# A change to a kernel

A Trainium2 kernel in raw Bass for eight cores. Each change is traced through the code before it is run; then its result is given, and at the end why.

## The inputs

From the reference program:

~~~python
kernel_name = 'mk_decoder_preln_d1_seqx_r8_e34ec3'
~~~

The reference program's inputs, by name, type and shape, before any split over the cores:

~~~text
x: float32 [16, 128, 256]
ctx_512: float32 [16, 128, 64]
L0_attn_W_qkv: float32 [256, 3072]
L0_attn_W_out: float32 [2048, 256]
L0_attn_s: float32 [1, 8, 4]
L0_xattn_Wq: float32 [2048, 256]
L0_xattn_w_kc_q: float32 [16, 128, 192]
L0_xattn_w_kc_kv: float32 [16, 128, 64]
L0_xattn_W_qr: float32 [16, 192, 64]
L0_xattn_W_kr: float32 [16, 64, 64]
L0_xattn_Wo: float32 [256, 2048]
L0_ffn_router_w: float32 [8, 256]
L0_ffn_norm_w: float32 [256]
L0_ffn_gate_w: float32 [8, 256, 128]
L0_ffn_up_w: float32 [8, 256, 128]
L0_ffn_down_w: float32 [8, 128, 256]
~~~

## The kernel

This version passes the check below. Parts that the changes do not touch are left out, as marked.

~~~python
import numpy as np
import concourse.bass as bass
from concourse import mybir
from contextlib import ExitStack
F32 = mybir.dt.float32
F32R = mybir.dt.float32r
I32 = mybir.dt.int32
ALU = mybir.AluOpType
ACT = mybir.ActivationFunctionType
AX = mybir.AxisListType
NCORES = 8
BATCHES = 16
NB = BATCHES // NCORES
P = 128
D = 256
DC = D // P
HD = 64
# ... lines 18 to 20 left out
SU, CU = 4, 2
SELF = NB * SU
UNITS = SELF + NB * CU
NSTAGE = 6
# ... lines 25 to 64 stand in the diff
def decoder_layer(nc, x, ctx, wqkv, wout, sink, wqr_t, wkr_t, wkcq_t, wq, wkckv, wo_t, router, norm_w,
                  experts, ident, mask, rope, rope_c, tri, out):
    with ExitStack() as stack:
        def sb(name, shape, dt=F32):
            return stack.enter_context(nc.sbuf_tensor(name, shape, dt))
        def sem(name):
            return stack.enter_context(nc.semaphore(name))
        def bank(name):
            return stack.enter_context(nc.psum_tensor(name, [P, 512], F32))
        def over(name, shape, dt, host, skip):
# ... lines 75 to 81 stand in the diff
        wout_sb = [sb(f"wout_{x}", [P, 16, D], F32R) for x in ("hi", "lo")]
        wqr_sb = sb("wqr_sb", [96, 2, 16, HD])
# ... lines 84 to 93 left out
        mask_sb = sb("mask_sb", [P, P])
# ... lines 95 to 100 stand in the diff
        router_f = sb("router_f", [P, DC, 8])
        router_w = [sb(f"router_w_{x}", [P, DC, 8], F32R) for x in ("hi", "lo")]
        tri_sb = sb("tri_sb", [P, 8, 8])
        X = sb("X", [P, NB, D])
# ... lines 105 to 111 stand in the diff
        ln_rs = [sb(f"ln_rs{part}", [P, NB, 2]) for part in range(3)]
        ln_also = [sb(f"ln_also{part}", [P, NB]) for part in range(3)]
# ... lines 114 to 128 stand in the diff
        table_keeper = sb("table_keeper", [P, 1])
        neg_peak, row_sum, inv_sum = [sb(name, [P, 4, 8]) for name in ("neg_peak", "row_sum", "inv_sum")]
        probs_t = [sb(f"probs_t{j}", [P, 512]) for j in range(2)]
        head_out = [[sb(f"head_out{i}_{x}", [P, 4, P], F32R) for x in ("hi", "lo")] for i in range(2)]
# ... lines 133 to 147 left out
        y_ps = bank("y_ps")
        ld_x, ld_const, ld_ident, ld_ctx = sem("ld_x"), sem("ld_const"), sem("ld_ident"), sem("ld_ctx")
        ld_rope = sem("ld_rope")
        ld_stage = [sem(f"ld_stage{i}") for i in range(NSTAGE)]
        ld_wkcq = [sem(f"ld_wkcq{v}") for v in range(2)]
        ld_wq = [sem(f"ld_wq{half}") for half in range(2)]
# ... lines 154 to 165 stand in the diff
        inv_ready, normed, last_normed = [sem(x) for x in ("inv_ready", "normed", "last_normed")]
        p_turned, p_t0_ready, p_t1_ready = sem("p_turned"), sem("p_t0_ready"), sem("p_t1_ready")
        pv_done, o_hi, o_ready, o_used = sem("pv_done"), sem("o_hi"), sem("o_ready"), sem("o_used")
        g_done, g_out, b_done, b_out = sem("fold_g_done"), sem("fold_g_out"), sem("fold_b_done"), sem("fold_b_out")
# ... lines 170 to 178 left out
        hidden_first, hidden_ready = sem("hidden_first"), sem("hidden_ready")
        h_turned, h_t_hi, h_t_ready = sem("h_turned"), sem("h_t_hi"), sem("h_t_ready")
        down_done, y_added = sem("down_done"), sem("y_added")
# ... lines 182 to 196 stand in the diff
        def proj_bank(*item):
            return proj_ps[BANKS.index(item) % 2]
        def wait_turn_bank(pe, *item):
            i = TURNS.index(item) - 2
            if i < 0:
                return
# ... lines 203 to 212 stand in the diff
                pe.wait_ge(p_t1_ready, which + 1)
            elif kind == "kv":
                pe.wait_ge(kv_ready, which + 1)
            else:
                pe.wait_ge(h_t_ready, which + 1)
        def wait_proj_bank(pe, *item):
            i = BANKS.index(item) - 2
# ... lines 220 to 229 stand in the diff
                pe.wait_ge(free, which + 1)
        def hidden_there(i):
            return (hidden_first, i + 1) if i < 2 else (hidden_ready, i - 1)
        def gate_bank(i):
            return proj_bank("gate", i) if i % 2 == 0 else score_ps[0]
        def up_bank(i):
# ... lines 236 to 247 stand in the diff
            return n == 0 or last_of_batch(n - 1)
        def scaled_here(part, b):
            return part == 1 and b == 0
# ... lines 251 to 258 left out
        def nothing():
            pass
        block = stack.enter_context(nc.Block())
# ... lines 262 to 279 stand in the diff
            load_chunk(2, wqkv[:, 2])
            for k in range(3, NPROJ):
# ... lines 282 to 286 left out
            sp.dma_start(ctx_sb[:], ctx.rearrange("b l d -> l b d")).then_inc(ld_ctx, 16)
            sp.dma_start(rope_c_sb[:], rope_c).then_inc(ld_ctx, 16)
            for dst, src in ((router_sb, router), (norm_sb, norm_w), (tri_sb, tri)):
# ... lines 290 to 302 stand in the diff
            sp.dma_start(wkckv_sb[:], wkckv).then_inc(ld_wkckv, 16)
# ... lines 304 to 310 left out
        def _(pe):
            def turn(dst, src):
                return nc.tensor.transpose(dst, src, ident_sb[:])
            def accumulate(ps, pairs, start, stop, left_lo, between=nothing, right_lo=None):
                for i, (left, right) in enumerate(pairs):
                    nc.tensor.matmul(ps, left[0], right[0], start=start and i == 0, stop=False)
                    if right_lo is None:
                        nc.tensor.matmul(ps, left[0], right[1], start=False, stop=False)
                if right_lo is not None:
                    pe.wait_ge(*right_lo)
                    for left, right in pairs:
                        nc.tensor.matmul(ps, left[0], right[1], start=False, stop=False)
                between()
                pe.wait_ge(*left_lo)
                for i, (left, right) in enumerate(pairs):
                    last = nc.tensor.matmul(ps, left[1], right[0], start=False, stop=stop and i == len(pairs) - 1)
                return last
            def turn_norm(k):
                pe.wait_ge(xn_ready, k + 1)
                if k < 2 * NB:
                    wait_turn_bank(pe, "ln", k)
                else:
                    pe.wait_ge(x_added, k - NB + 1)
                ps = norm_bank(k)
# ... lines 335 to 373 stand in the diff
                if n:
# ... lines 375 to 501 left out
            def logits(b):
                pe.wait_ge(xn_t_ready, 2 * NB + b + 1)
                pe.wait_ge(rw_ready, 4)
                accumulate(y_ps[:, 0:8],
                           [([t[:, c, :] for t in xn_t[b]], [w[:, c, :] for w in router_w]) for c in range(DC)],
                           True, True, (xn_t_ready, 2 * NB + b + 1)).then_inc(logit_done, 1)
            def experts_gate(b, half):
                i, cols = 2 * b + half, slice(half * 512, (half + 1) * 512)
# ... lines 510 to 516 stand in the diff
                else:
# ... lines 518 to 541 left out
            def experts_out(b, half, between=nothing):
# ... lines 543 to 548 left out
                accumulate((pv_ps, y_ps)[b][:, 0:D],
# ... lines 550 to 589 stand in the diff
                    turn_norm(2)
                if n == 9:
                    weigh_values(7)
                if n in (6, 8, 9):
# ... lines 594 to 601 stand in the diff
                    project_out(n - 3)
# ... lines 603 to 643 left out
        def _(dve):
# ... lines 645 to 673 left out
            def also(part, seqs):
                nc.vector.tensor_scalar(ln_also[part][:, seqs], ln_rs[part][:, seqs, 0], ALSO_TIMES[part], None,
                                        ALU.mult).then_inc(scale_ready, 1)
            def first_norms():
# ... lines 678 to 683 left out
                for b in range(NB):
# ... lines 685 to 691 stand in the diff
                dve.wait_ge(o_used, (SU * (i + 1)) if i < NB else SELF + CU * (i - NB + 1))
                nc.vector.tensor_tensor(X[:, b, :], y_ps[:, 0:D], X[:, b, :], ALU.add).then_inc(x_added, 1)
# ... lines 694 to 719 left out
            def steps_of(chain, count):
# ... lines 721 to 757 stand in the diff
                    dve.wait_ge(p_turned, 2 * (n - 3))
                b = batch_of(n)
# ... lines 760 to 766 stand in the diff
                    for i in range(4):
                        h = 4 * half + i
# ... lines 769 to 775 stand in the diff
# ... lines 776 to 798 left out
            def take_heads(n):
                dve.wait_ge(o_hi, n + 1)
                hi, lo = head_out[n % 2]
                low_half(flat(lo), pv_ps[:], flat(hi)).then_inc(o_ready, 1)
            def fold_b_out(v):
# ... lines 804 to 811 stand in the diff
                nc.vector.tensor_copy(fold_a[:, :, 2 * t:2 * t + 2, :],
                                      proj_bank("a", t)[:].rearrange("p (c i k) -> p c i k", c=DC, i=2))\
                    .then_inc(a_out, 1)
            def fold_n_out(t):
                dve.wait_ge(n_hi, t + 1)
                hi, lo = [flat(w)[:, t * 512:(t + 1) * 512] for w in fold_n]
# ... lines 818 to 827 left out
            def router(b):
# ... lines 829 to 841 left out
                own = r_log[:, :, None].to_broadcast([P, 8, 8])
                nc.vector.tensor_tensor(r_gt[:], other, own, ALU.is_gt)
                yield from step(nc.vector.tensor_tensor(r_eq[:], other, own, ALU.is_equal))
# ... lines 845 to 851 stand in the diff
# ... lines 852 to 883 left out
            def take_hidden(b, half):
                dve.wait_ge(h_t_hi, 2 * b + half + 1)
                hi, lo = hidden_t[half]
# ... lines 887 to 891 left out
# ... lines 892 to 910 stand in the diff
                if n and n != 7:
# ... lines 912 to 925 stand in the diff
# ... lines 926 to 964 left out
        def _(act):
# ... lines 966 to 1007 stand in the diff
                nc.scalar.activation(k_t[b][:, 0, :], turn_bank("kv", b)[:, 0:P], ACT.Copy).then_inc(kv_ready, 1)
# ... lines 1009 to 1059 left out
            def router_exp(b):
                act.wait_ge(r_arg_ready, b + 1)
# ... lines 1062 to 1068 stand in the diff
                                     scale=ln_also[2][:, b:b + 1]).then_inc(gate_tanh, 1)
# ... lines 1070 to 1082 left out
            def take_hidden(b, half):
# ... lines 1084 to 1086 left out
                    act.wait_ge(down_done, i - 1)
# ... lines 1088 to 1113 stand in the diff
                    if n >= 2 and n not in (3, 7, 9):
                        take_weights(n - 2)
                    if n == 9:
                        take_heads(7)
                        fold_n_out(2)
                    if n == 7:
                        take_latent_queries(1)
# ... lines 1121 to 1130 stand in the diff
                    take_weights(n - 2, both=True)
                if n == 7:
# ... lines 1133 to 1140 stand in the diff
                    fold_a_out(2)
# ... lines 1142 to 1177 left out
        def _(pool):
            def normalise(n):
                for half in range(halves_of(n)):
                    pool.wait_ge(inv_ready, parts_done(n, half))
                    heads = heads_in(n, half)
                    if n == UNITS - 1 and half == 1:
                        heads = slice(4, 6)
                    count = heads.stop - heads.start
# ... lines 1186 to 1201 stand in the diff
                nc.gpsimd.tensor_tensor(lo, landing(k)[0], hi.bitcast(F32), ALU.subtract)\
                    .then_inc(split_lo(k)[0], 1)
# ... lines 1204 to 1211 left out
            def rotate_latents():
# ... lines 1213 to 1220 left out
                for side in range(2):
                    nc.gpsimd.tensor_tensor(latents[:, :, side, 0:half], ctx_cos[:, :, 0:half], ctx_sb[:, :, half:HD],
                                            ALU.add)
# ... lines 1224 to 1240 stand in the diff
                    rotate_latents()
# ... lines 1242 to 1250 left out
    rope = np.stack([np.stack([cos, cos], 1), np.stack([-sin, sin], 1)], 1)
# ... lines 1252 to 1265 left out
    wqkv = banks.reshape(DC, P, NPROJ, 512).transpose(1, 2, 0, 3).reshape(P, NPROJ, 1024)
    wout = L0_attn_W_out.reshape(4, 2, 4, HD, D).transpose(0, 2, 1, 3, 4).reshape(2048, D)
    sink = L0_attn_s.reshape(4, 2, 4).transpose(0, 2, 1).reshape(32)
    rope, rope_c = _rope_tables()
# ... lines 1270 to 1295 left out
    split = {"x", "ctx"}
# ... lines 1297 to 1307 left out
~~~

## The check

Each version is built for the chip and then run in the instruction-level simulator with its race detector on. The run must end, and the outputs must be finite and agree with the reference within bounds. A version can fail by a data race, a semaphore race, a deadlock, NaN or inf, wrong values, a read of memory that it has not written, or a refusal by the build. The simulator fills memory that was never written with NaN and refuses most reads of bytes that still belong to an earlier tile.

## Change 1, to the kernel above

~~~diff
--- before.py
+++ after.py
@@ -25,40 +25,28 @@
 ROOT_MAGIC = 0x5f3759df
 ALSO_TIMES = [HD ** -0.5, -1.0, 0.5]
 RSTEPS = 8
-WARM = (0, 0)
-PROJ = ["k", "q0", "q1", "q2", "q3", "v"]
+PROJ = ["k", "q0", "v", "q1", "q2", "q3"]
 ROPED = ["k", "q0", "q1", "q2", "q3"]
-NPROJ, NROPE = len(PROJ), len(ROPED)
-ROPE_BUF = {"k": 0, "q0": 1, "q1": 2, "q2": 0, "q3": 2}
-ROPE_BEFORE = {"k": 3 - NROPE, "q0": 1 - NROPE, "q1": 4 - NROPE, "q2": 0, "q3": 2}
+NPROJ = len(PROJ)
+FIRST_PIECES = [("k", 0), ("k", 1), ("q0", 0), ("q0", 1), ("v", 0)]
+UNIT_PIECES = {0: [("q1", 0), ("q1", 1), ("v", 1)], 1: [("q2", 0), ("q2", 1)], 2: [("q3", 0), ("q3", 1)]}
+PIECES = FIRST_PIECES + [piece for u in range(3) for piece in UNIT_PIECES[u]]
+PARTNER = [row ^ 1 for row in range(32)]
 SPLIT_OUT, SPLIT_FFN, NSPLIT = 6, 10, 16
 EXPERT_ORDER = [4, 5, 0, 1, 2, 3]
 OUT_STEP = {1: 0, 2: 1, 3: 2, 4: 3}
 EXPERT_STEP = {5: [0], 6: [1], 7: [2], 8: [3], 10: [4, 5]}
-def self_inputs(n):
-    b, u = divmod(n, SU)
-    own = lambda *what: [(b, w) for w in what]
-    next_ = lambda *what: [(b + 1, w) for w in what if b + 1 < NB]
-    if n >= SELF:
-        return [], [], []
-    return [(own("q2", "q3") if b == 0 else own("q2"), own("q2"), own("q1")),
-            (own("v") if b == 0 else own("q3", "v"), own("q3"), own("q2")),
-            (next_("k", "q0"), next_("k", "q0"), own("q3")),
-            (next_("q1"), next_("q1"), next_("k", "q0"))][u]
-TURNS = [("ln", 0), ("k", 0), ("q0", 0)]
-BANKS = [("proj", 0, s) for s in range(3)]
+TURNS = [("ln", 0), ("ln", 1), ("rope", 0), ("rs", 0)]
+BANKS = [("proj", *piece) for piece in FIRST_PIECES]
 MID = {3: [("b", 0)], 5: [("at", 1)], 6: [("a", 1)], 7: [("a", 3)], 8: [("n", 0)], 9: [("n", 2)]}
 EARLY = {5: [("a", 0)], 6: [("at", 3)]}
 LATE = {1: [("g", 0)], 2: [("g", 1)], 3: [("b", 1)], 4: [("at", 0)], 5: [("at", 2)], 6: [("a", 2)],
         7: [("cq", 0), ("cq", 1)], 8: [("n", 1)]}
 for _n in range(10):
-    _made, _, _turned = self_inputs(_n)
-    _qk = [(_w, _b) for _b, _w in _turned] + ([("ln", 1)] if _n == 1 else [])
-    _weights = [("p0", _n - 2), ("p1", _n - 2)] if _n >= 2 else []
-    TURNS += _weights + _qk if _n == 3 else _qk + _weights
+    TURNS += [("p0", _n - 2), ("p1", _n - 2)] if _n >= 2 else []
     TURNS += {5: [("kv", 0)], 7: [("ln", 2)], 8: [("kv", 1)]}.get(_n, [])
-    _banks = [("proj", _b, PROJ.index(_w)) for _b, _w in _made]
-    BANKS += _banks[:1] + MID.get(_n, []) + EARLY.get(_n, []) + _banks[1:] + LATE.get(_n, [])
+    BANKS += [("proj", *_piece) for _piece in UNIT_PIECES.get(_n, [])]
+    BANKS += MID.get(_n, []) + EARLY.get(_n, []) + LATE.get(_n, [])
 TURNS += [("p0", 8), ("p1", 8), ("ln", 3), ("p0", 9), ("p1", 9), ("p0", 10), ("p1", 10), ("p0", 11), ("p1", 11),
           ("h", 0), ("h", 1), ("h", 2), ("h", 3)]
 BANKS += [("n", 3), ("cq", 3), ("gate", 0), ("up", 0), ("gate", 2), ("up", 2)]
@@ -75,7 +63,8 @@
             return nc.alloc_sbuf_tensor_at(name, shape, dt, offset=nc.lookup_mloc(host).addr + skip)
         stage = [sb(f"stage{i}", [P, 1024]) for i in range(NSTAGE)]
         big_w = [sb(f"big_w_{x}", [P, 6144], F32R) for x in ("hi", "lo")]
-        wqkv_sb = [w[:].rearrange("p (s c n) -> p s c n", s=NPROJ, c=DC) for w in big_w]
+        q_both = over("q_both", [P, SU, NB, 4, P], F32, "big_w_hi", 0)
+        paired_w = over("paired_w", [P, len(ROPED), DC, 4, 2, HD // 2, 2], F32, "big_w_lo", 0)
         gate_sb = [w[:, 0:2048].rearrange("p (c n) -> p c n", c=DC) for w in big_w]
         up_sb = [w[:, 2048:4096].rearrange("p (c n) -> p c n", c=DC) for w in big_w]
         down_sb = [w[:, 4096:6144].rearrange("p (e n) -> p e n", e=8) for w in big_w]
@@ -95,6 +84,8 @@
         no_mask = sb("no_mask", [P, P])
         sink_sb = sb("sink_sb", [P, 32])
         rope_sb = sb("rope_sb", [P, 2, 2, 16])
+        rope_w = sb("rope_w", [P, 2, 2, 32, 2])
+        rope_t = sb("rope_t", [P, 2, P])
         rope_c_sb = sb("rope_c_sb", [P, 2, HD])
         router_sb = sb("router_sb", [P, DC, 8])
         norm_sb = sb("norm_sb", [P, DC])
@@ -105,7 +96,7 @@
         xn_both = sb("xn", [P, 2, D])
         xn = [xn_both[:, i, :] for i in range(2)]
         xn_t = [[sb(f"xn_t{i}_{x}", [P, DC, P], F32R) for x in ("hi", "lo")] for i in range(2)]
-        xn_whole = sb("xn_whole", [P, DC, P])
+        xn_whole = sb("xn_whole", [P, DC, NB, P])
         xn_tf = [over(f"xn_tf{i}", [P, DC, P], F32, f"xn_t{i}_hi", 0) for i in range(2)]
         ln_st = sb("ln_st", [P, 6, 6])
         ln_mv = sb("ln_mv", [P, 6, 2])
@@ -114,15 +105,17 @@
         ln_square = sb("ln_square", [P, NB])
         ln_both = sb("ln_both", [P, NB])
         root = [sb(f"root_{x}", [P, NB]) for x in ("var", "half", "guess", "fix")]
-        q_t = [sb(f"q_t{i}", [P, 4, P]) for i in range(2)]
-        k_t = [sb(f"k_t{i}", [P, SU, P]) for i in range(2)]
+        k_both = sb("k_both", [P, NB, SU, P])
+        k_t = [k_both[:, b] for b in range(NB)]
+        latent_q = [sb(f"latent_q{i}", [P, 4, P]) for i in range(2)]
+        scaled_rope = sb("scaled_rope", [P, 2, NB, P])
+        partner = [sb(f"partner{i}", [P, 2, NB, P]) for i in range(2)]
+        rs_wide = partner[0][:, 0]
         v_n = [sb(f"v_n{i}", [P, 8, HD]) for i in range(2)]
         ctx_sb = sb("ctx_sb", [P, NB, HD])
         ctx_cos = sb("ctx_cos", [P, NB, HD])
         latents = sb("latents", [P, NB, 2, HD])
-        roped = [sb(f"roped{i}", [P, 8, 4, 16]) for i in range(3)]
-        fold_b = [over("fold_b0", [P, 512], F32, "xn", 0), over("fold_b1", [P, 512], F32, "roped1", 0)]
-        rot = [sb(f"rot{i}", [P, 2, 8, 2, 16]) for i in range(2)]
+        fold_b = [over("fold_b0", [P, 512], F32, "xn", 0), sb("fold_b1", [P, 512])]
         rows = [sb(f"probs{i}", [P, 8, P + 2]) for i in range(4)]
         probs = [r[:, :, 0:P] for r in rows]
         gate_keeper = sb("gate_keeper", [P, 8])
@@ -154,12 +147,16 @@
         ld_wqr, ld_wkr, ld_wo, ld_wkckv = [sem(f"ld_{x}") for x in ("wqr", "wkr", "wo", "wkckv")]
         ld_ffn = sem("ld_ffn")
         stored = sem("stored")
-        w_hi, qkv_lo, wout_lo, expert_lo = [sem(f"w_{x}") for x in ("hi", "qkv_lo", "wout_lo", "expert_lo")]
+        w_hi, wout_lo, expert_lo = [sem(f"w_{x}") for x in ("hi", "wout_lo", "expert_lo")]
         x_added, stats, norm_step, scale_ready = [sem(x) for x in ("x_added", "stats", "norm_step", "scale_ready")]
         xn_ready, ln_turned, xn_t_hi, xn_t_ready = sem("xn_ready"), sem("ln_turned"), sem("xn_t_hi"), sem("xn_t_ready")
         projected, v_out = sem("projected"), sem("v_out")
-        plain_out, rot_done, roped_done, qk_turned = sem("plain_out"), sem("rot_done"), sem("roped_done"), sem("qk_turned")
-        k_ready, q_ready = sem("k_ready"), sem("q_ready")
+        rope_plain, rope_laid, rope_turned, rope_turned_out = [
+            sem(x) for x in ("rope_plain", "rope_laid", "rope_turned", "rope_turned_out")]
+        rs_ready, rs_turned, rope_scaled = sem("rs_ready"), sem("rs_turned"), sem("rope_scaled")
+        paired = sem("paired")
+        swapped, cos_done = sem("swapped"), sem("cos_done")
+        sin_done, roped = [[sem(f"{x}{b}") for b in range(NB)] for x in ("sin_done", "roped")]
         zeroed = sem("zeroed")
         sink_ready = sem("sink_ready")
         scored, peaked, exped = sem("scored"), sem("peaked"), sem("exped")
@@ -182,15 +179,13 @@
         def flat(t):
             return t[:].rearrange("p a b -> p (a b)")
         def landing(k):
-            return stage[k % NSTAGE][:], (ld_stage[k % NSTAGE], 16 * (k // NSTAGE + 1))
+            return stage[k % NSTAGE][:], (ld_stage[k % NSTAGE], 16 * (k // NSTAGE + 1 + (k % NSTAGE == 0)))
         def split_place(k):
             if SPLIT_OUT <= k < SPLIT_FFN:
                 return [flat(w)[:, (k - SPLIT_OUT) * 1024:(k - SPLIT_OUT + 1) * 1024] for w in wout_sb]
             k = k if k < SPLIT_OUT else EXPERT_ORDER[k - SPLIT_FFN]
             return [w[:, k * 1024:(k + 1) * 1024] for w in big_w]
         def split_lo(k):
-            if k < SPLIT_OUT:
-                return qkv_lo, k + 1
             return (wout_lo, k - SPLIT_OUT + 1) if k < SPLIT_FFN else (expert_lo, k - SPLIT_FFN + 1)
         def turn_bank(*item):
             return turn_ps[TURNS.index(item) % 2]
@@ -203,10 +198,10 @@
             kind, which = TURNS[i]
             if kind == "ln":
                 pe.wait_ge(xn_t_ready, which + 1)
-            elif kind == "k":
-                pe.wait_ge(k_ready, which + 1)
-            elif kind[0] == "q":
-                pe.wait_ge(q_ready, SU * which + int(kind[1]) + 1)
+            elif kind == "rope":
+                pe.wait_ge(rope_turned_out, 1)
+            elif kind == "rs":
+                pe.wait_ge(rope_scaled, 1)
             elif kind == "p0":
                 pe.wait_ge(p_t0_ready, which + 1)
             elif kind == "p1":
@@ -220,10 +215,11 @@
             if i < 0:
                 return
             kind, which = BANKS[i][0], BANKS[i][-1]
-            if kind == "proj" and PROJ[which] == "v":
-                pe.wait_ge(v_out, BANKS[i][1] + 1)
+            if kind == "proj" and BANKS[i][1] == "v":
+                pe.wait_ge(v_out, which + 1)
             elif kind == "proj":
-                pe.wait_ge(rot_done, NROPE * BANKS[i][1] + which + 1)
+                pe.wait_ge(swapped, roped_piece(BANKS[i][1], which) + 1)
+                pe.wait_ge(cos_done, roped_piece(BANKS[i][1], which) + 1)
             else:
                 free = {"g": g_out, "b": b_out, "at": at_out, "a": a_out, "n": n_out, "cq": cq_ready,
                         "gate": silu_ready, "up": up_read}[kind]
@@ -236,12 +232,19 @@
             return proj_bank("up", i) if i % 2 == 0 else score_ps[1]
         def latent_query_bank(i):
             return score_ps[0] if i == CU else proj_bank("cq", i)
-        def proj_scale(b, what):
-            return ln_also[0][:, b:b + 1] if what[0] == "q" else ln_rs[0][:, b, 0:1]
+        def pairings(what, half):
+            return half + 1 if what == "k" else ROPED.index(what) + 2
+        def roped_piece(what, half):
+            return 2 * ROPED.index(what) + half
+        def piece_number(what, which):
+            return PIECES.index((what, which)) + 1
+        def roped_into(what, half):
+            into = k_both if what == "k" else q_both[:, int(what[1])]
+            return into[:, :, 2 * half:2 * half + 2, :].rearrange("p b m t -> p m b t")
         def norm_bank(k):
             return turn_bank("ln", k)[:, 0:D] if k < 2 * NB else y_ps[:, D:2 * D]
         def queries_of(n):
-            return q_t[n % 2]
+            return q_both[:, n % SU, n // SU] if n < SELF else latent_q[n % 2]
         def last_of_batch(n):
             return n in (SU - 1, SELF - 1, SELF + CU - 1, UNITS - 1)
         def first_of_batch(n):
@@ -262,18 +265,21 @@
         @block.sync
         def _(sp):
             def load_chunk(k, src):
-                if k >= NSTAGE:
+                if NSTAGE <= k < NSTAGE + NPROJ:
+                    what = PROJ[k - NSTAGE]
+                    sp.wait_ge(*((projected, piece_number("v", 1)) if what == "v" else (paired, pairings(what, 1))))
+                elif k >= NSTAGE:
                     sp.wait_ge(*split_lo(k - NSTAGE))
-                    if k - NSTAGE < NPROJ:
-                        sp.wait_ge(projected, k - NSTAGE + 1)
                 place, (loaded, _) = landing(k)
                 sp.dma_start(place, src).then_inc(loaded, 16)
             def load_expert(i):
                 load_chunk(SPLIT_FFN + i, experts[:, EXPERT_ORDER[i]])
             sp.dma_start(X[:], x.rearrange("b s d -> s b d")).then_inc(ld_x, 16)
+            sp.dma_start(rope_sb[:], rope).then_inc(ld_rope, 16)
             sp.dma_start(ident_sb[:], ident).then_inc(ld_ident, 16)
-            load_chunk(0, wqkv[:, 0])
-            sp.dma_start(rope_sb[:], rope).then_inc(ld_rope, 16)
+            halves = [w.rearrange("p (c h n) -> p h c n", c=DC, h=2) for w in (landing(0)[0], wqkv[:, 0])]
+            for half in range(2):
+                sp.dma_start(halves[0][:, half], halves[1][:, half]).then_inc(ld_stage[0], 16)
             load_chunk(1, wqkv[:, 1])
             sp.dma_start(mask_sb[:], mask).then_inc(ld_const, 16)
             sp.dma_start(sink_sb[:], sink.partition_broadcast(P)).then_inc(ld_const, 16)
@@ -290,13 +296,12 @@
                 sp.dma_start(dst[:], src).then_inc(ld_ffn, 16)
             for k in range(3):
                 load_chunk(SPLIT_OUT + k, wout[:, k])
-            sp.wait_ge(projected, NPROJ + PROJ.index("q0") + 1)
+            sp.wait_ge(projected, piece_number("q3", 1))
             sp.dma_start(wq_sb[:, 0:8], wq[:, 0:8]).then_inc(ld_wq[0], 16)
             load_chunk(SPLIT_OUT + 3, wout[:, 3])
             sp.wait_ge(g_done, 2)
             sp.dma_start(wo_sb[:], wo_t).then_inc(ld_wo, 16)
             load_expert(0)
-            sp.wait_ge(projected, NPROJ + PROJ.index("q2") + 1)
             sp.dma_start(wq_sb[:, 8:16], wq[:, 8:16]).then_inc(ld_wq[1], 16)
             load_expert(1)
             sp.wait_ge(b_done, 2)
@@ -335,39 +340,52 @@
                 for c in range(DC):
                     last = turn(ps[:, c * P:(c + 1) * P], xn[k % 2][:, c * P:(c + 1) * P])
                 last.then_inc(ln_turned, 1)
-            def project(b, what):
+            def turn_rope():
+                pe.wait_ge(rope_laid, 2)
+                wait_turn_bank(pe, "rope", 0)
+                for x in range(2):
+                    last = turn(turn_bank("rope", 0)[:, x * P:(x + 1) * P],
+                                rope_w[:, x].rearrange("p j e a -> p (j e a)"))
+                last.then_inc(rope_turned, 1)
+            def turn_scales():
+                pe.wait_ge(rs_ready, 1)
+                wait_turn_bank(pe, "rs", 0)
+                for b in range(NB):
+                    last = turn(turn_bank("rs", 0)[:, b * P:(b + 1) * P], rs_wide[:, b, :])
+                last.then_inc(rs_turned, 1)
+            def project(what, half, between=nothing):
                 seq = PROJ.index(what)
-                wait_proj_bank(pe, "proj", b, seq)
-                if b == 0:
-                    pe.wait_ge(xn_t_ready, 1)
-                    place, loaded = landing(seq)
-                    pe.wait_ge(*loaded)
-                    chunk = place.rearrange("p (c n) -> p c n", c=DC)
+                wait_proj_bank(pe, "proj", what, half)
+                pe.wait_ge(paired, pairings(what, half))
+                chunk = paired_w[:, ROPED.index(what)].rearrange("p c m j e a -> p c m (j e a)")
+                for m in range(2):
                     for c in range(DC):
-                        last = nc.tensor.matmul(proj_bank("proj", b, seq)[:], xn_whole[:, c, :], chunk[:, c, :],
+                        last = nc.tensor.matmul(proj_bank("proj", what, half)[:, m * NB * P:(m + 1) * NB * P],
+                                                chunk[:, c, 2 * half + m],
+                                                xn_whole[:, c].rearrange("p b t -> p (b t)"),
                                                 start=c == 0, stop=c == DC - 1)
-                    last.then_inc(projected, 1)
-                    return
-                if seq == 0:
-                    pe.wait_ge(xn_t_hi, b)
-                pe.wait_ge(w_hi, seq + 1)
-                accumulate(proj_bank("proj", b, seq)[:],
-                           [([t[:, c, :] for t in xn_t[b]], [w[:, seq, c, :] for w in wqkv_sb]) for c in range(DC)],
-                           True, True, (xn_t_ready, b + 1), right_lo=split_lo(seq)).then_inc(projected, 1)
-            def turn_qk(b, what):
-                pe.wait_ge(roped_done, b * NROPE + ROPED.index(what) + 1)
-                wait_turn_bank(pe, what, b)
-                ps = turn_bank(what, b)
-                src = roped[ROPE_BUF[what]][:].rearrange("p a b c -> p (a b c)")
-                for m in range(4):
-                    last = turn(ps[:, m * P:(m + 1) * P], src[:, m * P:(m + 1) * P])
-                last.then_inc(qk_turned, 1)
+                    if m == 0:
+                        between()
+                last.then_inc(projected, 1)
+            def project_values(b):
+                seq = PROJ.index("v")
+                wait_proj_bank(pe, "proj", "v", b)
+                place, loaded = landing(seq)
+                pe.wait_ge(*loaded)
+                chunk = place.rearrange("p (c n) -> p c n", c=DC)
+                for c in range(DC):
+                    last = nc.tensor.matmul(proj_bank("proj", "v", b)[:], xn_whole[:, c, b, :], chunk[:, c, :],
+                                            start=c == 0, stop=c == DC - 1)
+                last.then_inc(projected, 1)
+            def make(what, which):
+                if what == "v":
+                    project_values(which)
+                else:
+                    project(what, which)
             def scores(n):
                 b, u = batch_of(n), n % SU if n < SELF else 0
                 if n < SELF:
-                    pe.wait_ge(q_ready, n + 1)
-                    if u == 0:
-                        pe.wait_ge(k_ready, b + 1)
+                    pe.wait_ge(roped[b], roped_piece(f"q{u}", 1) + 1)
                 else:
                     pe.wait_ge(cq_ready, n - SELF + 1)
                     pe.wait_ge(kv_ready, b + 1)
@@ -510,7 +528,7 @@
                 if i == 0:
                     pe.wait_ge(expert_lo, 4)
                 if half == 0:
-                    pe.wait_ge(xn_t_hi, NB + b)
+                    pe.wait_ge(xn_t_hi, b + 1)
                     wait_proj_bank(pe, "gate", i)
                 elif b == 0:
                     pe.wait_ge(peaked, 2 * UNITS)
@@ -550,40 +568,28 @@
                            [([t[:, e, :] for t in hidden_t[half]], [w[:, 4 * half + e, :] for w in down_sb])
                             for e in range(4)],
                            half == 0, half == 1, (h_t_ready, 2 * b + half + 1), between).then_inc(down_done, 1)
-            def keep_busy(count):
-                for _ in range(count):
-                    nc.tensor.matmul(y_ps[:, 0:P], no_mask[:], no_mask[:], start=True, stop=True)
-            pe.wait_ge(zeroed, 1)
-            keep_busy(WARM[0])
             pe.wait_ge(ld_ident, 16)
-            turn_norm(0)
-            keep_busy(WARM[1])
-            project(0, "k")
-            project(0, "q0")
-            turn_qk(0, "k")
-            project(0, "q1")
-            turn_qk(0, "q0")
+            for b in range(NB):
+                turn_norm(b)
+            turn_rope()
+            pe.wait_ge(xn_t_ready, NB)
+            for what, which in FIRST_PIECES:
+                if (what, which) == ("k", 0):
+                    project(what, which, turn_scales)
+                else:
+                    make(what, which)
             for n in range(10):
-                made, _, turned = self_inputs(n)
                 scores(n)
                 if n == 8:
                     project_out(4)
-                for b, what in turned if n != 3 else ():
-                    turn_qk(b, what)
-                if n == 1:
-                    turn_norm(1)
                 if n >= 3:
                     weigh_values(n - 3)
-                for b, what in made[:1] if n != 3 else ():
-                    project(b, what)
+                for what, which in UNIT_PIECES.get(n, []):
+                    make(what, which)
                 if n >= 2:
                     turn_weights(n - 2, MID.get(n, ()) if n < 9 else ())
                 if n == 9:
                     fold_outputs(2)
-                for b, what in turned if n == 3 else ():
-                    turn_qk(b, what)
-                for b, what in made if n == 3 else ():
-                    project(b, what)
                 for piece, i in EARLY.get(n, ()):
                     fill[piece](i)
                 if n == 7:
@@ -594,8 +600,6 @@
                     project_out(n - 3)
                 if n == 8:
                     turn_latents(1)
-                for b, what in made[1:]:
-                    project(b, what)
                 for piece, i in LATE.get(n, ()):
                     fill[piece](i)
                 if n in (3, 4, 5):
@@ -685,7 +689,7 @@
                     center_tokens(b, b)
                 yield from then(nc.vector.tensor_scalar(root[0][:], ln_mv[:, 0:NB, 1], LN_EPS, None, ALU.add))
                 yield from inverse_root(ln_rs[0][:, :, 0], NB)
-                also(0, slice(0, NB))
+                nc.vector.tensor_copy(rs_wide, ln_rs[0][:, :, 0:1].to_broadcast([P, NB, P])).then_inc(rs_ready, 1)
             def residual_and_norm(i):
                 b, part = i % NB, 1 + i // NB
                 k = NB + i
@@ -721,37 +725,40 @@
                 return [lambda: next(chain, None)] * count
             def low_half(dst, whole, hi):
                 return nc.vector.tensor_tensor(dst, whole, hi.bitcast(F32), ALU.subtract)
-            def split(k):
-                dve.wait_ge(w_hi, k + 1)
-                hi, lo = split_place(k)
-                low_half(lo, landing(k)[0], hi).then_inc(split_lo(k)[0], 1)
             def take_tokens(k, hi_too=False):
                 hi, lo = xn_t[k % 2]
                 if hi_too:
                     dve.wait_ge(ln_turned, k + 1)
                     nc.vector.tensor_copy(flat(hi), norm_bank(k)).then_inc(xn_t_hi, 1)
-                dve.wait_ge(xn_t_hi, k if k < NB else k - NB)
+                dve.wait_ge(xn_t_hi, k - 2 * NB + 1)
                 low_half(flat(lo), norm_bank(k), flat(hi)).then_inc(xn_t_ready, 1)
-            def rotate(b, what):
-                r, seq = ROPED.index(what), PROJ.index(what)
-                i = b * NROPE + r
-                src = proj_bank("proj", b, seq)[:].rearrange("p (h t a d) -> p h t a d", t=2, a=2, d=16)[:, :, :, 0, :]
-                dve.wait_ge(plain_out, i + 1)
+            def scale_rope():
+                dve.wait_ge(rope_turned_out, 1)
+                dve.wait_ge(rs_turned, 1)
+                scales = turn_bank("rs", 0)[:, 0:NB * P].rearrange("p (b t) -> p b t", b=NB)
+                nc.vector.tensor_tensor(scaled_rope[:], scales[:, None].to_broadcast([P, 2, NB, P]),
+                                        rope_t[:, :, None].to_broadcast([P, 2, NB, P]), ALU.mult)\
+                    .then_inc(rope_scaled, 1)
+            def rope_piece(what, half):
+                i = roped_piece(what, half)
+                bank = proj_bank("proj", what, half)[:].rearrange("p (m b t) -> p m b t", m=2, b=NB)
+                swap, into = partner[i % 2], roped_into(what, half)
+                dve.wait_ge(projected, piece_number(what, half))
+                if i == 0:
+                    dve.wait_ge(rope_scaled, 1)
                 if i >= 2:
-                    dve.wait_ge(roped_done, i - 1)
-                for x in range(2):
-                    last = nc.vector.scalar_tensor_tensor(
-                        out=rot[i % 2][:, x], in0=src, scalar=proj_scale(b, what),
-                        in1=rope_sb[:, x][:, None].to_broadcast([P, 8, 2, 16]), op0=ALU.mult, op1=ALU.mult)
-                last.then_inc(rot_done, 1)
-            def add_rotated(b, what):
-                i = b * NROPE + ROPED.index(what)
-                dve.wait_ge(rot_done, i + 1)
-                dst = roped[ROPE_BUF[what]][:].rearrange("p h (t a) d -> p h t a d", a=2)[:, :, :, 0, :]
-                for t in range(2):
-                    last = nc.vector.tensor_tensor(dst[:, :, t, :], rot[i % 2][:, 0, :, t, :],
-                                                   rot[i % 2][:, 1, :, 1 - t, :], ALU.add)
-                last.then_inc(roped_done, 1)
+                    for b in range(NB):
+                        dve.wait_ge(roped[b], i - 1)
+                nc.vector.stream_shuffle(swap[:], bank, PARTNER).then_inc(swapped, 1)
+                nc.vector.tensor_tensor(into, bank, scaled_rope[:, 0][:, None].to_broadcast([P, 2, NB, P]), ALU.mult)\
+                    .then_inc(cos_done, 1)
+                dve.wait_ge(swapped, i + 1)
+                nc.vector.tensor_tensor(swap[:, :, 0], swap[:, :, 0],
+                                        scaled_rope[:, 1, 0][:, None].to_broadcast([P, 2, P]), ALU.mult)\
+                    .then_inc(sin_done[0], 1)
+                dve.wait_ge(cos_done, i + 1)
+                dve.wait_ge(sin_done[0], i + 1)
+                nc.vector.tensor_tensor(into[:, :, 0], into[:, :, 0], swap[:, :, 0], ALU.add).then_inc(roped[0], 1)
             def peaks(n, others=(), middle=()):
                 buf, u, masked = n % 4, n % SU, n < SELF
                 if n >= 4:
@@ -760,7 +767,7 @@
                 if masked:
                     dve.wait_ge(sink_ready, SU)
                 elif not scaled_here(1, b):
-                    dve.wait_ge(scale_ready, b + 2)
+                    dve.wait_ge(scale_ready, b + 1)
                 for half in range(2):
                     dve.wait_ge(scored, 2 * n + half + 1)
                     nc.vector.memset(gate_keeper[:, 2 * buf + half:2 * buf + half + 1], 0.0)
@@ -769,7 +776,7 @@
                         last = nc.vector.tensor_tensor_reduce(
                             out=rows[buf][:, h, 1:P + 1], in0=score_ps[half][:, i * P:(i + 1) * P],
                             in1=(mask_sb if masked else no_mask)[:],
-                            scale=-1.0 if masked or scaled_here(1, b) else ln_also[1][:, b:b + 1],
+                            scale=-HD ** -0.5 if masked else -1.0 if scaled_here(1, b) else ln_also[1][:, b:b + 1],
                             scalar=rows[buf][:, h, P + 1:P + 2] if masked else -MASKED,
                             op0=ALU.add, op1=ALU.min, accum_out=neg_peak[:, buf, h:h + 1])
                         if i == 3:
@@ -804,8 +811,6 @@
                 dve.wait_ge(b_done, v + 1)
                 if v == 0:
                     dve.wait_ge(ln_turned, NB)
-                else:
-                    dve.wait_ge(qk_turned, NROPE + ROPED.index("q0") + 1)
                 nc.vector.tensor_copy(fold_b[v][:], proj_bank("b", v)[:]).then_inc(b_out, 1)
             def fold_a_out(t):
                 dve.wait_ge(a_done, t + 1)
@@ -845,7 +850,7 @@
                 yield from step(nc.vector.tensor_tensor(r_eq[:], r_eq[:], tri_sb[:], ALU.mult))
                 yield from step(nc.vector.tensor_tensor(r_gt[:], r_gt[:], r_eq[:], ALU.add))
                 yield from step(nc.vector.reduce_sum(r_rank[:], r_gt[:], AX.X))
-                dve.wait_ge(scale_ready, NB + b + 2)
+                dve.wait_ge(scale_ready, NB + b + 1)
                 nc.vector.tensor_scalar(r_arg[:], r_log[:], r_max[:], ln_both[:, b:b + 1], ALU.subtract, ALU.mult)\
                     .then_inc(r_arg_ready, 1)
                 yield
@@ -892,19 +897,13 @@
             dve.wait_ge(zeroed, 1)
             dve.wait_ge(ld_x, 16)
             weave(first_norms())
-            dve.wait_ge(ld_rope, 16)
-            split(0)
-            rotate(0, "k")
-            add_rotated(0, "k")
-            rotate(0, "q0")
-            add_rotated(0, "q0")
-            split(1)
-            rotate(0, "q1")
-            split(2)
+            scale_rope()
+            for what, half in FIRST_PIECES:
+                if what != "v":
+                    rope_piece(what, half)
             dve.wait_ge(ld_const, 16 * 2)
             fold_out = {"b": fold_b_out, "a": fold_a_out, "n": fold_n_out}
             for n in range(10):
-                _, rotated, _ = self_inputs(n)
                 peaks(n, middle=[lambda: take_heads(6)] if n == 9 else ())
                 if n >= 4 and n not in (7, 9):
                     take_heads(n - 3)
@@ -912,14 +911,11 @@
                     inverse_sums(n - 1)
                 if n == 3:
                     take_heads(0)
-                if n == 1:
-                    take_tokens(1)
+                for what, half in UNIT_PIECES.get(n, []):
+                    if what != "v":
+                        rope_piece(what, half)
                 if n >= 2 and n not in (3, 7, 9):
                     take_weights(n - 2)
-                for b, what in rotated:
-                    rotate(b, what)
-                if n < 3:
-                    split(3 + n)
                 if n == 3:
                     router_weights()
                 if n == 9:
@@ -966,42 +962,31 @@
             def split(k):
                 place, loaded = landing(k)
                 act.wait_ge(*loaded)
-                if k >= SPLIT_FFN:
-                    act.wait_ge(projected, NB * NPROJ)
+                if k >= SPLIT_FFN and EXPERT_ORDER[k - SPLIT_FFN] < SU:
+                    act.wait_ge(scored, 2 * (SU + EXPERT_ORDER[k - SPLIT_FFN] + 1))
                 nc.scalar.activation(split_place(k)[0], place, ACT.Copy).then_inc(w_hi, 1)
             def take_tokens(k):
                 act.wait_ge(ln_turned, k + 1)
-                if k == 0 or NB <= k < 2 * NB:
-                    nc.scalar.activation(flat(xn_tf[k % 2] if k else xn_whole), norm_bank(k), ACT.Copy)\
+                if k < 2 * NB:
+                    nc.scalar.activation(xn_tf[k % 2][:] if k >= NB else xn_whole[:, :, k, :],
+                                         norm_bank(k).rearrange("p (c t) -> p c t", c=DC), ACT.Copy)\
                         .then_inc(xn_t_ready, 1)
                 else:
                     nc.scalar.activation(flat(xn_t[k % 2][0]), norm_bank(k), ACT.Copy)\
                         .then_inc(xn_t_hi, 1)
-            def take_plain(b, what):
-                seq = PROJ.index(what)
-                act.wait_ge(projected, b * NPROJ + seq + 1)
-                act.wait_ge(scale_ready, 1)
-                ps = proj_bank("proj", b, seq)
-                scale = proj_scale(b, what)
-                if what == "v":
-                    nc.scalar.activation(v_n[b][:].rearrange("p a b -> p (a b)"), ps[:], ACT.Copy, scale=scale)\
-                        .then_inc(v_out, 1)
-                    return
-                if b * NROPE + ROPE_BEFORE[what] >= 0:
-                    act.wait_ge(qk_turned, b * NROPE + ROPE_BEFORE[what] + 1)
-                dst = roped[ROPE_BUF[what]][:].rearrange("p h (t a) d -> p h t a d", a=2)[:, :, :, 1, :]
-                src = ps[:].rearrange("p (h t a d) -> p h t a d", t=2, a=2, d=16)[:, :, :, 1, :]
-                nc.scalar.activation(dst, src, ACT.Copy, scale=scale).then_inc(plain_out, 1)
-            def take_qk(b, what):
-                act.wait_ge(qk_turned, b * NROPE + ROPED.index(what) + 1)
-                ps = turn_bank(what, b)
-                if what == "k":
-                    nc.scalar.activation(flat(k_t[b]), ps[:], ACT.Copy).then_inc(k_ready, 1)
-                else:
-                    n = b * SU + int(what[1])
-                    if n >= 2:
-                        act.wait_ge(scored, 2 * n - 2)
-                    nc.scalar.activation(flat(q_t[n % 2]), ps[:], ACT.Copy).then_inc(q_ready, 1)
+            def pair_dims(what, halves=(slice(0, 4),)):
+                place, (loaded, count) = landing(PROJ.index(what))
+                for half, heads in enumerate(halves):
+                    act.wait_ge(loaded, count if half == len(halves) - 1 else 16)
+                    for c in range(DC) if len(halves) == 2 else (slice(0, DC),):
+                        src = place.rearrange("p (c m j a e) -> p c m j e a", c=DC, m=4, j=2, a=2)[:, c, heads]
+                        last = nc.scalar.activation(paired_w[:, ROPED.index(what), c, heads], src, ACT.Copy)
+                    last.then_inc(paired, 1)
+            def take_values(b):
+                act.wait_ge(projected, piece_number("v", b))
+                act.wait_ge(rs_ready, 1)
+                nc.scalar.activation(v_n[b][:].rearrange("p a b -> p (a b)"), proj_bank("proj", "v", b)[:], ACT.Copy,
+                                     scale=ln_rs[0][:, b, 0:1]).then_inc(v_out, 1)
             def take_latents(b):
                 act.wait_ge(kv_turned, b + 1)
                 act.wait_ge(scored, 2 * SU * (b + 1))
@@ -1062,7 +1047,7 @@
                 nc.scalar.activation(r_exp[:], r_arg[:], ACT.Exp).then_inc(r_exped, 1)
             def gate_tanhs(b, half):
                 act.wait_ge(gate_done, 2 * b + half + 1)
-                act.wait_ge(scale_ready, NB + b + 2)
+                act.wait_ge(scale_ready, NB + b + 1)
                 if b:
                     act.wait_ge(silu_ready, 2 * b + half - 1)
                 nc.scalar.activation(gate_t[half], gate_bank(2 * b + half)[:], ACT.Tanh,
@@ -1088,26 +1073,21 @@
                 nc.scalar.activation(flat(hidden_t[half][0]), turn_bank("h", i)[:], ACT.Copy).then_inc(h_t_hi, 1)
             act.wait_ge(zeroed, 1)
             nc.scalar.activation(table_keeper[:], no_mask[:, 0:1], ACT.Exp)
-            take_tokens(0)
-            split(0)
-            take_plain(0, "k")
-            split(1)
-            take_plain(0, "q0")
-            take_qk(0, "k")
-            split(2)
-            take_plain(0, "q1")
-            take_qk(0, "q0")
-            split(3)
+            for k in range(NB):
+                take_tokens(k)
+            act.wait_ge(rope_turned, 1)
+            nc.scalar.activation(flat(rope_t), turn_bank("rope", 0)[:, 0:2 * P], ACT.Copy).then_inc(rope_turned_out, 1)
+            pair_dims("k", (slice(0, 2), slice(2, 4)))
+            pair_dims("q0")
+            take_values(0)
+            pair_dims("q1")
             fold_out = {"g": fold_g_out, "at": fold_at_out, "n": fold_n_out}
             for n in range(10):
-                made, _, turned = self_inputs(n)
                 def between():
-                    for b, what in turned if n == 3 else ():
-                        take_qk(b, what)
-                    for b, what in made[:1]:
-                        take_plain(b, what)
-                    if n in (0, 1):
-                        split(4 + n)
+                    if n == 0:
+                        take_values(1)
+                    if n < 2:
+                        pair_dims(f"q{n + 2}")
                     for piece, i in MID.get(n, ()):
                         if piece == "at":
                             fold_at_out(i)
@@ -1121,10 +1101,6 @@
                     for piece, i in EARLY.get(n, ()):
                         if piece == "at":
                             fold_at_out(i)
-                for b, what in turned if n != 3 else ():
-                    take_qk(b, what)
-                if n == 1:
-                    take_tokens(1)
                 if n >= 3:
                     take_heads(n - 3)
                 if n in (3, 7, 9):
@@ -1133,8 +1109,6 @@
                     take_tokens(2)
                     take_latent_queries(0)
                 exponentials(n, between)
-                for b, what in made[1:]:
-                    take_plain(b, what)
                 if n in (5, 8):
                     take_latents(n // 8)
                 if n == 6:
@@ -1186,16 +1160,18 @@
                     nc.gpsimd.tensor_tensor(probs[n % 4][:, heads, :], probs[n % 4][:, heads, :],
                                             inv_sum[:, n % 4, heads][:, :, None].to_broadcast([P, count, P]), ALU.mult)\
                         .then_inc(normed, 1)
-            def add_rotated(b, what):
-                i = b * NROPE + ROPED.index(what)
-                pool.wait_ge(rot_done, i + 1)
-                dst = roped[ROPE_BUF[what]][:].rearrange("p h (t a) d -> p h t a d", a=2)[:, :, :, 0, :]
-                for t in range(2):
-                    last = nc.gpsimd.tensor_tensor(dst[:, :, t, :], rot[i % 2][:, 0, :, t, :],
-                                                   rot[i % 2][:, 1, :, 1 - t, :], ALU.add)
-                last.then_inc(roped_done, 1)
+            def rope_piece(what, half):
+                i = roped_piece(what, half)
+                swap, into = partner[i % 2], roped_into(what, half)
+                pool.wait_ge(swapped, i + 1)
+                nc.gpsimd.tensor_tensor(swap[:, :, 1], swap[:, :, 1],
+                                        scaled_rope[:, 1, 1][:, None].to_broadcast([P, 2, P]), ALU.mult)\
+                    .then_inc(sin_done[1], 1)
+                pool.wait_ge(cos_done, i + 1)
+                pool.wait_ge(sin_done[1], i + 1)
+                nc.gpsimd.tensor_tensor(into[:, :, 1], into[:, :, 1], swap[:, :, 1], ALU.add).then_inc(roped[1], 1)
             def split(k):
-                pool.wait_ge(w_hi, k + 1)
+                pool.wait_ge(w_hi, k - SPLIT_OUT + 1)
                 if k >= SPLIT_FFN and EXPERT_ORDER[k - SPLIT_FFN] < 4:
                     pool.wait_ge(at_done, 4)
                 hi, lo = split_place(k)
@@ -1224,17 +1200,26 @@
                     last = nc.gpsimd.tensor_tensor(latents[:, :, side, half:HD], ctx_cos[:, :, half:HD],
                                                    ctx_sb[:, :, 0:half], ALU.add)
                 last.then_inc(kv_copied, 1)
+            for x in range(2):
+                nc.gpsimd.memset(rope_w[:, x], 1.0 - x).then_inc(rope_plain, 1)
             nc.gpsimd.memset(no_mask[:], 0.0).then_inc(zeroed, 1)
+            pool.wait_ge(rope_plain, 2)
+            pool.wait_ge(ld_rope, 16)
+            for a in range(2):
+                nc.gpsimd.tensor_copy(rope_w[:, :, :, 0:16, a],
+                                      rope_sb[:, :, 1 - a][:, :, None].to_broadcast([P, 2, 2, 16])).then_inc(rope_laid, 1)
             pool.wait_ge(ld_const, 16 * 2)
             for u in range(SU):
                 place_sinks(u)
-            pool.wait_ge(roped_done, 2)
-            add_rotated(0, "q1")
+            for what, half in FIRST_PIECES:
+                if what != "v":
+                    rope_piece(what, half)
             for n in range(12):
                 if n:
                     normalise(n - 1)
-                for b, what in self_inputs(n)[1]:
-                    add_rotated(b, what)
+                for what, half in UNIT_PIECES.get(n, []):
+                    if what != "v":
+                        rope_piece(what, half)
                 if n in OUT_STEP:
                     split(SPLIT_OUT + OUT_STEP[n])
                 if n == 4:
~~~

### Trace

**1. The diff, hunk by hunk.**
- Constants: PROJ becomes k, q0, v, q1, q2, q3. PIECES, UNIT_PIECES and PARTNER are new, and TURNS and BANKS are rebuilt.
- Overlays: `q_both` on `big_w_hi`, `paired_w` on `big_w_lo`.
- Buffers: `rope_w`, `rope_t`, `scaled_rope`, `partner`, `k_both`, `latent_q` and a real `fold_b1` are added. `roped`, `rot` and `q_t` go, and `xn_whole` gains a batch dimension.
- Semaphores: `qkv_lo`, `plain_out`, `rot_done`, `k_ready` and others go. `rope_*`, `rs_*`, `paired`, `swapped`, `cos_done` and per-batch `sin_done` and `roped` come.
- `landing`: stage 0 counts gain 16. Bank waits are rewritten.
- SP: rope loads earlier, chunk 0 loads as two DMAs on `ld_stage[0]`, and later chunks wait on `paired` or `projected`.
- PE: `turn_rope`, `turn_scales`, `project` and `project_values`; `keep_busy` is removed.
- DVE: `scale_rope`, `rope_piece`, shifted `scale_ready` thresholds, and a -HD**-0.5 scale in `peaks`.
- ACT: `pair_dims`, `take_values`, and a `scored` wait before expert splits.
- Pool: `rope_w` is built, `rope_piece` added, `w_hi` offset by SPLIT_OUT.

**2. Overlay sizes.** `q_both` has 4·2·4·128 = 4096 words and `paired_w` has 5·2·4·2·32·2 = 5120. Both fit in 6144. Named SBUF growth is rope_w 1, rope_t 1, xn_whole 1, scaled_rope 2, partner 4 and fold_b1 2 KiB, less roped 6 and rot 4 KiB: 1 KiB net. The total cannot be formed from the printed lines.

**3. Do expert weights overwrite live queries?** Expert chunks 4 and 5 go to hi columns 4096 to 6143, beyond `q_both`. Chunk e below 4 covers exactly `q_both[:, e]`. ACT waits for `scored` ≥ 2·(4+e+1). For e=0 that is 10, which unit 4 (the second batch's q0) reaches; for e=3 it is 16, unit 7. Closed by `act.wait_ge(scored, ...)`.

On the lo side, chunk 4 covers `paired_w` for q3. SP issues `load_expert(0)` only after `sp.wait_ge(projected, piece_number("q3", 1))`, which is 12. Landing, ACT hi and Pool lo follow it through semaphores, so no matmul still reads that region.

**4. Turn banks.** `("rope",0)` has index 2 and waits on ln 0. `("rs",0)` has index 3 and waits on ln 1. `("p0",0)` waits for `rope_turned_out` 1, and `("p1",0)` for `rope_scaled` 1. Each names the last reader of its bank, so the banks close.

**5. Startup cycle?** DVE's first shuffle waits for `rope_scaled`, which needs `rs_turned`. PE issues `turn_scales` inside the first `project`, after m=0, needing only `rs_ready` and the token copies. PE then finishes m=1 and increments `projected`. (k,1) uses the other bank. (q0,0) needs `swapped` 1 and `cos_done` 1, which DVE gives after piece (k,0). No cycle appears. The m=1 start flag clears bank bits, but the m=0 group has already ended; the Trainium skill's PSUM page says that data stays.

**6. Projection order.** PIECES is k0, k1, q00, q01, v0, q10, q11, v1, q20, q21, q30, q31. PE makes them in this order, and numbers run from 1 to 12. Piece (q1,0) takes the bank of (q0,1), roped piece 3, and waits for `swapped` and `cos_done` 4. (q1,1) takes v0's bank and waits for `v_out` 1. Both PSUM readers of a roped bank are covered.

**7. Rope arithmetic.** The old code gave dst[t] = x_t·cos + x_{1-t}·rope[1][1-t]. The new layout is (j e a) and row^1 swaps a. `rope_w[..., a]` takes `rope_sb[:, :, 1 - a]`, the same factor. Rows e from 16 upward keep 1 and 0 from `1.0 - x`, so they pass unchanged. The inverse root reaches q and k through `scaled_rope`, and HD^-0.5 moves into `peaks`. Values agree.

**8. `partner` and `into` hazards.** At i≥2, DVE waits for both `roped[b]` ≥ i-1, so the add that last read this `partner` buffer is done. Pool waits for `swapped` before its multiply, then for `cos_done` and `sin_done[1]` before its add. Batch 1 columns belong to Pool and batch 0 columns to DVE after the cosine write. `rs_wide` aliases `partner[0]`, but its PE reads end before `rs_turned`, which precedes `rope_scaled`. No mixed increments occur here, since each batch has its own semaphore.

**9. Chunk 0 in two DMAs.** The writers are:

`for half in range(2): sp.dma_start(halves[0][:, half], ...).then_inc(ld_stage[0], 16)`

Nothing stands between the two, so both are in flight with one semaphore. It runs 0, 16, 32. The readers are in `pair_dims("k", (slice(0, 2), slice(2, 4)))`:

`act.wait_ge(loaded, count if half == len(halves) - 1 else 16)`

For half 0 the threshold is 16; for half 1 `count` is 16·(0+1+1) = 32.

The reads are right in shape: half 0 of each c has 256 columns, heads 0 and 1 of the four 128-column groups. Does 16 mean that half 0 landed? The Trainium skill's DMA page states that completion is not FIFO per issuing engine, and that with two DMAs in flight on one semaphore, early completions of the second can fill the count for the first. Its advice is one semaphore per in-flight slot. So a value of 16 can be met by the second half's increments, or by a mixture. Nothing waits between the two issues to exclude that.

**10. Does another wait cover it?** Before `pair_dims`, ACT waits for `ln_turned` and `rope_turned`. These rest on X, ident and rope loads, each with its own semaphore, and none depends on chunk 0. ACT therefore meets the 16 with only the stage semaphore for ordering. The suspicion stays open and becomes a finding: the first wait can be satisfied by different increments.

By contrast, printed `ld_const` is waited at its full 32, and the two `wq` halves use `ld_wq[0]` and `ld_wq[1]`.

**11. Later users of the stage semaphores.** Chunk 6 issues after `paired` ≥ 2, so after 32, and `landing(6)` expects 48. Chunk 7 is on stage 1 and expects 32. Chunk 8 waits for `projected` ≥ 8 before overwriting v. These are consistent.

**12. Thresholds shifted by one.** `also(0, ...)` vanishes, and the `scale_ready` thresholds b+2 and NB+b+2 become b+1 and NB+b+1. `xn_t_hi` now starts at tokens 2·NB, and its waits k-2·NB+1 and b+1 match. Pool's `w_hi` wait k-6+1 matches, since ACT splits start at chunk 6.

**13. Weighing.** Banks, overlays, counts and arithmetic close. The one open place is the partial wait of 16 on `ld_stage[0]` while two DMAs that each add 16 are in flight. The race detector should meet it at ACT's first `pair_dims`, early in the run. It would be classed as a semaphore race rather than a data race, because the wait itself is ambiguous. Some doubt remains over whether the simulator treats DMAs of one queue as ordered. The forecast is a semaphore race.

Verdict before the run: it fails with a semaphore race (chance of passing: 22 in 100).

### Result

The version failed with a semaphore race.

~~~text
SemaphoreRace: Activation (I-1696) waits for semaphore $105 ld_stage0 >= 16, which can be met by SP (I-72) (incremented it to 16) and also by SP (I-73) (incremented it to 32): on hardware the wait may pass after either.
~~~

## Trying a fix

Steps 9 and 10 found this fault. The message's I-72 and I-73 are SP's two half-chunk DMAs, and Activation's I-1696 is the first `pair_dims("k", ...)` wait for `ld_stage0` >= 16. Each half needs its own semaphore; `landing` must then drop the extra 16.

~~~diff
--- before.py
+++ after.py
@@ -143,4 +143,5 @@
         ld_rope = sem("ld_rope")
         ld_stage = [sem(f"ld_stage{i}") for i in range(NSTAGE)]
+        ld_first_half = sem("ld_first_half")
         ld_wkcq = [sem(f"ld_wkcq{v}") for v in range(2)]
         ld_wq = [sem(f"ld_wq{half}") for half in range(2)]
@@ -180,5 +181,5 @@
             return t[:].rearrange("p a b -> p (a b)")
         def landing(k):
-            return stage[k % NSTAGE][:], (ld_stage[k % NSTAGE], 16 * (k // NSTAGE + 1 + (k % NSTAGE == 0)))
+            return stage[k % NSTAGE][:], (ld_stage[k % NSTAGE], 16 * (k // NSTAGE + 1))
         def split_place(k):
             if SPLIT_OUT <= k < SPLIT_FFN:
@@ -280,5 +281,5 @@
             halves = [w.rearrange("p (c h n) -> p h c n", c=DC, h=2) for w in (landing(0)[0], wqkv[:, 0])]
             for half in range(2):
-                sp.dma_start(halves[0][:, half], halves[1][:, half]).then_inc(ld_stage[0], 16)
+                sp.dma_start(halves[0][:, half], halves[1][:, half]).then_inc((ld_first_half, ld_stage[0])[half], 16)
             load_chunk(1, wqkv[:, 1])
             sp.dma_start(mask_sb[:], mask).then_inc(ld_const, 16)
@@ -978,5 +979,5 @@
                 place, (loaded, count) = landing(PROJ.index(what))
                 for half, heads in enumerate(halves):
-                    act.wait_ge(loaded, count if half == len(halves) - 1 else 16)
+                    act.wait_ge(*((loaded, count) if half == len(halves) - 1 else (ld_first_half, 16)))
                     for c in range(DC) if len(halves) == 2 else (slice(0, DC),):
                         src = place.rearrange("p (c m j a e) -> p c m j e a", c=DC, m=4, j=2, a=2)[:, c, heads]
~~~

Each half now has one DMA, one semaphore and one wait for 16, so neither completion can stand for the other. Chunk 6 still issues after `paired` 2, behind both waits, and `landing` then gives 32 for chunk 6 and 48 for chunk 12. One semaphore is added to a set well inside 256, as far as the printed names show. The remaining risk is a second fault, later in this large change, that the early stop hid. Chance of passing: 84 in 100.

The patched version passed the check.

The run confirms that the failing wait was the fault that stopped the check, and the check found no second fault behind it; the patched version was not run on a chip. The patch cures the fault: each half is named by its own wait. It adds no wait, keeps the two-part load and the start on the first half, and costs one semaphore. The printed lines show no other partial wait on DMAs in flight together.

## Why change 1 failed

The deciding rule comes from the message, and the Trainium skill's DMA page agrees: completion is not FIFO per issuing engine, so a threshold that either of two in-flight DMAs can supply does not say which one landed. Before the change one DMA loaded chunk 0, so the wait for its stage semaphore asked for the full count. A chip would be exposed too: by the same page ACT could copy bytes of the first half into `paired_w` before they land. That harm was not run.

The trace in hindsight. The forecast before the first run was right. Steps 9 and 10 decided it, and both hold. The result settles the doubt in step 13 over whether the simulator treats DMAs of one queue as ordered: here it did not accept SP issue order. Step 2 formed no space total because lines are left out; the failing version was built and run, which settles that it fits.

To carry over. When one load is split into several DMAs so that a consumer can start on the first part, check that each partial wait has its own semaphore, or that every DMA it does not count is ordered after the wait or after the completion of the DMAs it counts. With DMAs in flight together on one semaphore, a threshold below their full total does not say which DMA landed.
